# A change to a kernel

A Trainium2 kernel in Tile for eight cores. Each change is traced through the code before it is run; then its result is given, and at the end why.

## The inputs

From the reference program:

~~~python
kernel_name = 'mk_sandwich_d1_jaxref_r8_cba5d4'
~~~

The reference program's inputs, by name, type and shape, before any split over the cores:

~~~text
L0_attn_x: bfloat16 [16, 256, 256]
L0_attn_Wq_w: bfloat16 [256, 256]
L0_attn_Wdkv_w: bfloat16 [64, 256]
L0_attn_Wuk_w: bfloat16 [256, 64]
L0_attn_Wuv_w: bfloat16 [256, 64]
L0_attn_Wo_w: bfloat16 [256, 256]
L0_ffn_router_w: bfloat16 [256, 8]
L0_ffn_gate_up_w: bfloat16 [8, 256, 256]
L0_ffn_down_w: bfloat16 [8, 128, 256]
L0_ffn_shared_gate_w: bfloat16 [256, 128]
L0_ffn_shared_up_w: bfloat16 [256, 128]
L0_ffn_shared_down_w: bfloat16 [128, 256]
~~~

## The kernel

This version passes the check below. Lines that stand in the diff are not repeated here, as marked.

~~~python
import concourse.bass as bass
import concourse.tile as tile
from concourse import mybir
from contextlib import ExitStack
F32 = mybir.dt.float32
F16 = mybir.dt.float16
BF16 = mybir.dt.bfloat16
ACT = mybir.ActivationFunctionType
ALU = mybir.AluOpType
EPS = 1e-5
def input_shard_spec():
    return {"L0_attn_x": (("core_a", "core_b", "hbm"), None, None)}
def kernel(tc, ins, outs):
    nc = tc.nc
    out = outs[0]
    x_d = ins["L0_attn_x"]
    with ExitStack() as es:
        cst = es.enter_context(tc.tile_pool(name="cst", bufs=1))
        wrk = es.enter_context(tc.tile_pool(name="wrk", bufs=2))
        pss = es.enter_context(tc.tile_pool(name="pss", bufs=4, space=bass.MemoryType.PSUM))
        psc = es.enter_context(tc.tile_pool(name="psc", bufs=2, space=bass.MemoryType.PSUM))
        psy = es.enter_context(tc.tile_pool(name="psy", bufs=2, space=bass.MemoryType.PSUM))
        def bank(pool, name, dt=F32):
# ... lines 24 to 47 stand in the diff
        tri = cst.tile([128, 128], F16, name="tri")
        mhalf = cst.tile([128, 1], F32, name="mhalf")
        st_all = cst.tile([128, 16, 9], F32, name="st_all")
        zw = cst.tile([128, 512], F16, name="zw")
        nc.vector.memset(zw[:], 0.0)
        def ident(t):
            nc.vector.memset(t[:], 0.0)
            nc.gpsimd.affine_select(out=t[:], in_=t[:], compare_op=ALU.not_equal, fill=1.0, base=0, pattern=[[-1, 128]], channel_multiplier=1)
        nc.vector.memset(st_all[:], 0.0)
        nc.vector.memset(st_all[:, :, 8:9], 256.0 * EPS)
# ... lines 58 to 270 stand in the diff
~~~

## The check

Each version is built for the chip and then run in the instruction-level simulator with its race detector on. The run must end, and the outputs must be finite and agree with the reference within bounds. A version can fail by a data race, a semaphore race, a deadlock, NaN or inf, wrong values, a read of memory that it has not written, or a refusal by the build. The simulator fills memory that was never written with NaN and refuses most reads of bytes that still belong to an earlier tile. Tile gives a tile its slot at its first write; tiles of one tag take their slots in the order in which the code first writes them, while other ready work may be reordered; a deadlock over slots is found when the kernel is built.

## Change 1, to the kernel above

~~~diff
--- before.py
+++ after.py
@@ -24,24 +24,24 @@
             return pool.tile([128, 512 if dt == F32 else 1024], dt, tag="b", name=name)
         x_sb = cst.tile([128, 4, 256], BF16, name="x_sb")
         xv = x_d[:, :, :].rearrange("s (t p) c -> p (s t) c", p=128)
-        def wload(eng, name, shape, ap):
+        def wload(name, shape, ap):
             t = cst.tile(shape, BF16, name=name)
-            eng.dma_start(out=t[:], in_=ap)
+            nc.sync.dma_start(out=t[:], in_=ap)
             return t
         rows = lambda w: w[:, :].rearrange("(k p) c -> p k c", p=128)
         nc.sync.dma_start(out=x_sb[:, 0:2, :], in_=xv[:, 0:2, :])
-        wq = wload(nc.scalar, "wq", [128, 2, 256], rows(ins["L0_attn_Wq_w"]))
-        wdkv = wload(nc.sync, "wdkv", [64, 256], ins["L0_attn_Wdkv_w"][:, :])
-        wuk = wload(nc.scalar, "wuk", [128, 2, 64], rows(ins["L0_attn_Wuk_w"]))
+        wuk = wload("wuk", [128, 2, 64], rows(ins["L0_attn_Wuk_w"]))
+        wq = wload("wq", [128, 2, 256], rows(ins["L0_attn_Wq_w"]))
+        wdkv = wload("wdkv", [64, 256], ins["L0_attn_Wdkv_w"][:, :])
+        wo = wload("wo", [128, 2, 256], rows(ins["L0_attn_Wo_w"]))
+        wuv = wload("wuv", [128, 2, 64], rows(ins["L0_attn_Wuv_w"]))
         nc.sync.dma_start(out=x_sb[:, 2:4, :], in_=xv[:, 2:4, :])
-        wo = wload(nc.sync, "wo", [128, 2, 256], rows(ins["L0_attn_Wo_w"]))
-        wuv = wload(nc.sync, "wuv", [128, 2, 64], rows(ins["L0_attn_Wuv_w"]))
-        wr = wload(nc.sync, "wr", [128, 2, 8], rows(ins["L0_ffn_router_w"]))
-        wsg = wload(nc.sync, "wsg", [128, 2, 128], rows(ins["L0_ffn_shared_gate_w"]))
-        wsu = wload(nc.sync, "wsu", [128, 2, 128], rows(ins["L0_ffn_shared_up_w"]))
-        wsd = wload(nc.sync, "wsd", [128, 256], ins["L0_ffn_shared_down_w"][:, :])
-        wgu = wload(nc.sync, "wgu", [128, 8, 2, 256], ins["L0_ffn_gate_up_w"][:, :, :].rearrange("e (k p) f -> p e k f", p=128))
-        wdn = wload(nc.sync, "wdn", [128, 8, 256], ins["L0_ffn_down_w"][:, :, :].rearrange("e i d -> i e d"))
+        wr = wload("wr", [128, 2, 8], rows(ins["L0_ffn_router_w"]))
+        wsg = wload("wsg", [128, 2, 128], rows(ins["L0_ffn_shared_gate_w"]))
+        wsu = wload("wsu", [128, 2, 128], rows(ins["L0_ffn_shared_up_w"]))
+        wsd = wload("wsd", [128, 256], ins["L0_ffn_shared_down_w"][:, :])
+        wgu = wload("wgu", [128, 8, 2, 256], ins["L0_ffn_gate_up_w"][:, :, :].rearrange("e (k p) f -> p e k f", p=128))
+        wdn = wload("wdn", [128, 8, 256], ins["L0_ffn_down_w"][:, :, :].rearrange("e i d -> i e d"))
         idb = cst.tile([128, 128], BF16, name="idb")
         idh = cst.tile([128, 128], F16, name="idh")
         idf = cst.tile([128, 128], F32, name="idf")
@@ -58,213 +58,361 @@
         nc.vector.memset(mhalf[:], -0.5)
         ident(idb)
         ident(idh)
-        nc.vector.memset(tri[:], 0.0)
-        nc.gpsimd.affine_select(out=tri[:], in_=tri[:], compare_op=ALU.is_ge, fill=-60000.0, base=0, pattern=[[1, 128]], channel_multiplier=-1)
+        nc.vector.memset(tri[:], 1.0)
+        nc.gpsimd.affine_select(out=tri[:], in_=tri[:], compare_op=ALU.is_ge, fill=0.0, base=0, pattern=[[1, 128]], channel_multiplier=-1)
         ident(idf)
         ke = cst.tile([64, 2, 256], F16, name="ke")
         nc.vector.memset(ke[:], 0.0)
         v_sb = cst.tile([128, 4, 16, 17], F16, name="v_sb")
         nc.gpsimd.memset(v_sb[:, :, :, 16:17], 1.0)
         wps = bank(pss, "warm")
-        for _ in range(6):
+        for _ in range(7):
             nc.tensor.matmul(wps[:], zw[:, 0:128], zw[:], start=True, stop=True)
-        def stats(i, src, name):
+        OPS = []
+        BY = {}
+        def op(name, eng, dur, deps, fn, alloc=None, reads=(), after=(), boost=0.0):
+            o = dict(name=name, eng=eng, dur=dur, deps=list(deps), fn=fn, alloc=alloc, reads=list(reads), after=list(after), boost=boost)
+            OPS.append(o)
+            BY[name] = o
+        C = {}
+        def sb(key, shape, dt, bufs=4):
+            tag = "_".join(w for w in key.split(".") if not w.isdigit())
+            C[key] = wrk.tile(shape, dt, tag=tag, name=tag, bufs=bufs)
+            return C[key]
+        def ps(pool, key, dt=F32):
+            C[key] = bank(pool, key.replace(".", "_"), dt)
+            return C[key]
+        def copy(eng, o, i):
+            return nc.scalar.copy(o, i) if eng == "A" else nc.vector.tensor_copy(o, i)
+        def cd(eng, cols):
+            return 0.07 + cols * (0.00083 if eng == "A" else 0.00104)
+        def pe(n, cols):
+            return n * max(cols / 1900.0, 0.04) + 0.02
+        def stats(tag, i, src, src_dep, reads=(), r_out=None, boost=0.0):
             st = st_all[:, i, :]
-            mv = wrk.tile([128, 2], F32, tag="mv_" + name, name="mv_" + name, bufs=4)
-            nc.vector.bn_stats(st[:, 0:6], src)
-            nc.vector.bn_aggr(mv[:], st)
-            r = wrk.tile([128, 1], F32, tag="r_" + name, name="r_" + name, bufs=4)
-            nc.gpsimd.tensor_tensor(r[:], mv[:, 1:2], mhalf[:], ALU.pow)
-            return mv, r
-        def wT(w, name):
-            ps = bank(pss, name + "_ps", BF16)
-            t = cst.tile([128, 2, 256], BF16, name=name)
+            op(tag + ".bn", "D", 0.335, [src_dep], lambda: nc.vector.bn_stats(st[:, 0:6], src()), reads=reads, boost=boost)
+            op(tag + ".ag", "D", 0.08, [tag + ".bn"], lambda: nc.vector.bn_aggr(sb(tag + ".mv", [128, 2], F32)[:], st), boost=boost)
+            def pw():
+                r = sb(tag + ".r", [128, 1], F32)[:] if r_out is None else r_out()
+                C[tag + ".rr"] = r
+                nc.gpsimd.tensor_tensor(r, C[tag + ".mv"][:, 1:2], mhalf[:], ALU.pow)
+            op(tag + ".pw", "G", 0.51, [tag + ".ag"], pw, boost=boost + 5)
+        ARR = {"x0": 11.05, "wuk": 11.35, "wq": 11.8, "wdkv": 12.1, "wo": 12.5, "wuv": 12.9, "x1": 13.3, "wr": 13.7, "wsh": 15.0, "wgu": 18.2, "wdn": 20}
+        wqT = cst.tile([128, 2, 256], F16, name="wqT")
+        woT = cst.tile([128, 2, 256], BF16, name="woT")
+        mk = cst.tile([128, 2, 2, 256], F16, name="mk")
+        nv = cst.tile([128, 2, 256], F16, name="nv")
+        ve = cst.tile([64, 256], F16, name="ve")
+        xhT = cst.tile([128, 4, 2, 128], F16, name="xhT")
+        qT = cst.tile([128, 4, 2, 128], F16, name="qT")
+        kT = cst.tile([128, 4, 4, 128], F16, name="kT")
+        xc = cst.tile([128, 4, 256], F32, name="xc")
+        def wT(w, t, nm, eng):
+            def f():
+                p = ps(psc, nm + "T.ps", BF16)
+                for k in range(2):
+                    for o in range(2):
+                        nc.tensor.transpose(p[:, k * 256 + o * 128 : k * 256 + o * 128 + 128], w[:, o, k * 128 : (k + 1) * 128], idb[:])
+            op(nm + "T.mm", "P", pe(4, 128), [nm], f, alloc=("psc", nm + "T.ps"))
+            op(nm + "T", eng, cd(eng, 512), [nm + "T.mm"], lambda: copy(eng, t[:], C[nm + "T.ps"][:, 0:512].rearrange("p (k o) -> p k o", k=2)), reads=[nm + "T.ps"])
+        def f_ke():
+            p = ps(pss, "ke.ps")
             for k in range(2):
-                for o in range(2):
-                    nc.tensor.transpose(ps[:, k * 256 + o * 128 : k * 256 + o * 128 + 128], w[:, o, k * 128 : (k + 1) * 128], idb[:])
-            nc.scalar.copy(t[:], ps[:, 0:512].rearrange("p (k o) -> p k o", k=2))
-            return t
-        xhT = cst.tile([128, 2, 512], F16, name="xhT")
-        xc = cst.tile([128, 4, 256], F32, name="xc")
-        mx_ = []
-        def ln1(s):
-            ps = bank(psc, "xhT_ps", F16)
-            for t in range(2):
-                tt = 2 * s + t
-                mv, r = stats(tt, x_sb[:, tt, :], "ln1")
-                mx_.append(mv)
-                xh = wrk.tile([128, 256], F16, tag="xh", name="xh")
-                nc.vector.tensor_scalar(xh[:], x_sb[:, tt, :], mv[:, 0:1], r[:], ALU.subtract, ALU.mult)
+                nc.tensor.matmul(p[0:64, 0:256], wuk[:, k, :], wq[:, k, :], start=(k == 0), stop=(k == 1))
+        def f_kec(e):
+            kv = C["ke.ps"][0:64, 0:256].rearrange("l (h e s) -> l h e s", e=2, s=16)
+            nc.scalar.copy(ke[:, e, :].rearrange("l (h e s) -> l h e s", e=2, s=16)[:, :, e, :], kv[:, :, e, :])
+        op("ke.mm", "P", 0.43, ["wuk", "wq"], f_ke, alloc=("pss", "ke.ps"))
+        for e in range(2):
+            op("ke%d" % e, "A", 0.18, ["ke.mm"], lambda e=e: f_kec(e), reads=["ke.ps"])
+        wT(wq, wqT, "wq", "A")
+        def f_mk(k):
+            nc.tensor.matmul(ps(pss, "mk%d.ps" % k)[:], wdkv[:, k * 128 : (k + 1) * 128], ke[:].rearrange("l e o -> l (e o)"), start=True, stop=True)
+        for k, eng in ((0, "A"), (1, "D")):
+            op("mk%d.mm" % k, "P", 0.4, ["ke0", "ke1", "wdkv"], lambda k=k: f_mk(k), alloc=("pss", "mk%d.ps" % k))
+            op("mk%d" % k, eng, cd(eng, 512), ["mk%d.mm" % k], lambda k=k, eng=eng: copy(eng, mk[:, k], C["mk%d.ps" % k][:].rearrange("p (e o) -> p e o", e=2)), reads=["mk%d.ps" % k])
+        wT(wo, woT, "wo", "A")
+        def f_ve():
+            p = ps(psc, "ve.ps")
+            for k in range(2):
+                nc.tensor.matmul(p[0:64, 0:256], wuv[:, k, :], woT[:, k, :], start=(k == 0), stop=(k == 1))
+        op("ve.mm", "P", pe(2, 256), ["woT", "wuv"], f_ve, alloc=("psc", "ve.ps"))
+        op("ve", "A", 0.28, ["ve.mm"], lambda: nc.scalar.copy(ve[:], C["ve.ps"][0:64, 0:256]), reads=["ve.ps"])
+        def f_nv():
+            p = ps(psc, "nv.ps")
+            for k in range(2):
+                nc.tensor.matmul(p[:, k * 256 : (k + 1) * 256], wdkv[:, k * 128 : (k + 1) * 128], ve[:], start=True, stop=True)
+        op("nv.mm", "P", pe(2, 256), ["ve"], f_nv, alloc=("psc", "nv.ps"))
+        op("nv", "A", 0.48, ["nv.mm"], lambda: nc.scalar.copy(nv[:], C["nv.ps"][:].rearrange("p (k o) -> p k o", k=2)), reads=["nv.ps"])
+        def proj(tt):
+            T = "%d" % tt
+            stats("l1." + T, tt, lambda: x_sb[:, tt, :], "x%d" % (tt // 2))
+            mv = lambda: C["l1." + T + ".mv"]
+            op("xh." + T, "D", 0.256, ["l1." + T + ".pw"], lambda: nc.vector.tensor_scalar(sb("xh." + T, [128, 256], F16)[:], x_sb[:, tt, :], mv()[:, 0:1], C["l1." + T + ".rr"], ALU.subtract, ALU.mult))
+            op("xc." + T, "G", 0.9, ["l1." + T + ".ag"], lambda: nc.gpsimd.tensor_scalar(xc[:, tt, :], x_sb[:, tt, :], mv()[:, 0:1], None, ALU.subtract), after=["l1.1.pw"] if tt < 2 else ["l1.3.pw"])
+            def f_t():
+                p = ps(psc, "xhT.ps." + T, F16)
                 for k in range(2):
-                    nc.tensor.transpose(ps[:, k * 256 + t * 128 : k * 256 + t * 128 + 128], xh[:, k * 128 : (k + 1) * 128], idh[:])
-            nc.vector.tensor_copy(xhT[:, :, s * 256 : (s + 1) * 256], ps[:, 0:512].rearrange("p (k t) -> p k t", k=2))
-            for t in range(2):
-                tt = 2 * s + t
-                nc.gpsimd.tensor_scalar(xc[:, tt, :], x_sb[:, tt, :], mx_[tt][:, 0:1], None, ALU.subtract)
-        ln1(0)
-        wqT = wT(wq, "wqT")
-        wdT = cst.tile([128, 2, 64], BF16, name="wdT")
-        ps = bank(pss, "wdT_ps", BF16)
-        for k in range(2):
-            nc.tensor.transpose(ps[:, k * 64 : k * 64 + 64], wdkv[:, k * 128 : (k + 1) * 128], idb[0:64, 0:64])
-        nc.scalar.copy(wdT[:], ps[:, 0:128].rearrange("p (k o) -> p k o", k=2))
-        ps = bank(pss, "ke_ps")
-        for k in range(2):
-            nc.tensor.matmul(ps[0:64, 0:256], wuk[:, k, :], wq[:, k, :], start=(k == 0), stop=(k == 1))
-        kv = ps[0:64, 0:256].rearrange("l (h e s) -> l h e s", e=2, s=16)
-        for e in range(2):
-            nc.scalar.copy(ke[:, e, :].rearrange("l (h e s) -> l h e s", e=2, s=16)[:, :, e, :], kv[:, :, e, :])
-        ckT = cst.tile([64, 512], F16, name="ckT")
-        qT = cst.tile([128, 2, 512], F16, name="qT")
-        kT = cst.tile([128, 2, 2, 512], F16, name="kT")
-        def proj(s):
-            ts = slice(s * 256, (s + 1) * 256)
-            ps = bank(pss, "ck_ps")
-            for k in range(2):
-                nc.tensor.matmul(ps[0:64, 0:256], wdT[:, k, :], xhT[:, k, ts], start=(k == 0), stop=(k == 1))
-            nc.vector.tensor_copy(ckT[:, ts], ps[0:64, 0:256])
-            ps = bank(pss, "q_ps")
-            for g in range(2):
+                    nc.tensor.transpose(p[:, k * 128 : k * 128 + 128], C["xh." + T][:, k * 128 : (k + 1) * 128], idh[:])
+            op("xhT.mm." + T, "P", pe(2, 128), ["xh." + T], f_t, alloc=("psc", "xhT.ps." + T))
+            op("xhT." + T, "D", 0.2, ["xhT.mm." + T], lambda: nc.vector.tensor_copy(xhT[:, tt], C["xhT.ps." + T][:, 0:256].rearrange("p (k t) -> p k t", k=2)), reads=["xhT.ps." + T])
+            def f_k():
+                p = ps(psy, "k.ps." + T)
+                for eg in range(4):
+                    e, g = eg // 2, eg % 2
+                    for k in range(2):
+                        nc.tensor.matmul(p[:, eg * 128 : (eg + 1) * 128], mk[:, k, e, g * 128 : (g + 1) * 128], xhT[:, tt, k, :], start=(k == 0), stop=(k == 1))
+            def f_q():
+                p = ps(psy, "q.ps." + T)
+                for g in range(2):
+                    for k in range(2):
+                        nc.tensor.matmul(p[:, g * 128 : (g + 1) * 128], wqT[:, k, g * 128 : (g + 1) * 128], xhT[:, tt, k, :], start=(k == 0), stop=(k == 1))
+            def f_v():
+                p = ps(psy, "v.ps." + T)
                 for k in range(2):
-                    nc.tensor.matmul(ps[:, g * 256 : (g + 1) * 256], wqT[:, k, g * 128 : (g + 1) * 128], xhT[:, k, ts], start=(k == 0), stop=(k == 1))
-            nc.scalar.copy(qT[:, :, ts], ps[:].rearrange("p (g t) -> p g t", g=2))
-            for g in range(2):
-                ps = bank(pss, "k_ps")
-                for e in range(2):
-                    nc.tensor.matmul(ps[:, e * 256 : (e + 1) * 256], ke[:, e, g * 128 : (g + 1) * 128], ckT[:, ts], start=True, stop=True)
-                if g == 0:
-                    nc.vector.tensor_copy(kT[:, :, g, ts], ps[:].rearrange("p (e t) -> p e t", e=2))
+                    nc.tensor.matmul(p[:, 0:256], xhT[:, tt, k, :], nv[:, k, :], start=(k == 0), stop=(k == 1))
+            qe = "A" if tt < 2 else "D"
+            op("k.mm." + T, "P", pe(8, 128), ["xhT." + T, "mk0", "mk1"], f_k, alloc=("psy", "k.ps." + T))
+            op("k." + T, "D", 0.6, ["k.mm." + T], lambda: nc.vector.tensor_copy(kT[:, tt], C["k.ps." + T][:].rearrange("p (e t) -> p e t", e=4)), reads=["k.ps." + T])
+            op("q.mm." + T, "P", pe(4, 128), ["xhT." + T, "wqT"], f_q, alloc=("psy", "q.ps." + T))
+            op("q." + T, qe, cd(qe, 256), ["q.mm." + T], lambda: copy(qe, qT[:, tt], C["q.ps." + T][:, 0:256].rearrange("p (g t) -> p g t", g=2)), reads=["q.ps." + T])
+            op("v.mm." + T, "P", pe(2, 256), ["xhT." + T, "nv"], f_v, alloc=("psy", "v.ps." + T))
+            op("v." + T, "D", 0.335, ["v.mm." + T], lambda: nc.vector.tensor_copy(v_sb[:, tt, :, 0:16], C["v.ps." + T][:, 0:256].rearrange("p (h d) -> p h d", d=16)), reads=["v.ps." + T])
+        for tt in range(4):
+            proj(tt)
+        last = {}
+        def attn(tt):
+            s, t = tt // 2, tt % 2
+            def f_s(kb, jp):
+                if jp == 0:
+                    C["p.%d.%d" % (tt, kb)] = wrk.tile([128, 4, 4, 128], F16, tag="p", name="p", bufs=4)
+                b = [ps(pss, "s.ps.%d.%d.%d" % (tt, kb, jp * 2 + jj)) for jj in range(2)]
+                for ge in range(4):
+                    g, e = ge // 2, ge % 2
+                    for jj in range(2):
+                        j = jp * 2 + jj
+                        r = slice(32 * j, 32 * j + 32)
+                        nc.tensor.matmul(
+                            b[jj][:, ge * 128 : ge * 128 + 128], kT[r, 2 * s + kb, e * 2 + g, :], qT[r, tt, g, :],
+                            start=True, stop=True, tile_position=(32 * j, 0), skip_group_check=True,
+                        )
+            def f_e(kb, j):
+                p = C["p.%d.%d" % (tt, kb)][:, j, :, :]
+                last["exp"] = nc.scalar.activation(p, C["s.ps.%d.%d.%d" % (tt, kb, j)][:].rearrange("p (h q) -> p h q", q=128), ACT.Exp, scale=0.25)
+            def f_m(kb, j):
+                p = C["p.%d.%d" % (tt, kb)][:, j, :, :]
+                if j % 2 == 0:
+                    nc.vector.tensor_tensor(p, p, tri[:].unsqueeze(1).broadcast_to([128, 4, 128]), ALU.mult)
                 else:
-                    nc.scalar.copy(kT[:, :, g, ts], ps[:].rearrange("p (e t) -> p e t", e=2))
-        ve = cst.tile([64, 256], F16, name="ve")
-        def vproj(s):
-            ps = bank(psc, "v_ps")
-            for t in range(2):
-                nc.tensor.matmul(ps[:, t * 256 : (t + 1) * 256], ckT[:, s * 256 + t * 128 : s * 256 + t * 128 + 128], ve[:], start=True, stop=True)
-            nc.vector.tensor_copy(v_sb[:, 2 * s : 2 * s + 2, :, 0:16], ps[:].rearrange("p (t h d) -> p t h d", t=2, d=16))
-        proj(0)
-        woT = wT(wo, "woT")
-        ps = bank(pss, "ve_ps")
-        for k in range(2):
-            nc.tensor.matmul(ps[0:64, 0:256], wuv[:, k, :], woT[:, k, :], start=(k == 0), stop=(k == 1))
-        nc.vector.tensor_copy(ve[:], ps[0:64, 0:256])
-        vproj(0)
-        last_exp = [None]
-        def attn(s, t):
-            trib = tri[:].unsqueeze(1).broadcast_to([128, 4, 128])
-            pts = []
+                    nc.gpsimd.affine_select(out=p, in_=p, compare_op=ALU.is_ge, fill=0.0, base=0, pattern=[[0, 4], [1, 128]], channel_multiplier=-1)
+            def f_av(kb, j):
+                if kb == 0 and j == 0:
+                    ps(psy, "y.ps.%d" % tt)
+                yp = C["y.ps.%d" % tt]
+                for ge in range(4):
+                    h = (ge // 2) * 8 + j * 2 + ge % 2
+                    nc.tensor.matmul(yp[:, h * 17 : h * 17 + 17], C["p.%d.%d" % (tt, kb)][:, j, ge, :], v_sb[:, 2 * s + kb, h, :], start=(kb == 0 and j == 0 and ge == 0), stop=(kb == t), skip_group_check=True)
             for kb in range(t + 1):
-                p = wrk.tile([128, 4, 4, 128], F16, tag="p%d" % kb, name="p%d" % kb)
-                pts.append(p)
-                for j in range(4):
-                    ps = bank(pss, "s_ps")
-                    if kb == t:
-                        nc.tensor.matmul(ps[:].rearrange("p (e q) -> p e q", e=4), idh[:], trib, start=True, stop=False, skip_group_check=True)
-                    r = slice(32 * j, 32 * j + 32)
-                    for ge in range(4):
-                        g, e = ge // 2, ge % 2
-                        nc.tensor.matmul(
-                            ps[:, ge * 128 : ge * 128 + 128],
-                            kT[r, e, g, s * 256 + kb * 128 : s * 256 + kb * 128 + 128],
-                            qT[r, g, s * 256 + t * 128 : s * 256 + t * 128 + 128],
-                            start=(kb != t), stop=True, tile_position=(32 * j, 0), skip_group_check=True,
-                        )
-                    last_exp[0] = nc.scalar.activation(p[:, j, :, :], ps[:].rearrange("p (h q) -> p h q", q=128), ACT.Exp, scale=0.25)
-            yp = bank(psy, "y_ps")
-            for h in range(16):
-                g, j, e = h // 8, (h % 8) // 2, h % 2
-                for kb in range(t + 1):
-                    nc.tensor.matmul(yp[:, h * 17 : h * 17 + 17], pts[kb][:, j, g * 2 + e, :], v_sb[:, 2 * s + kb, h, :], start=(kb == 0), stop=(kb == t))
-            return yp
-        wcs, x2s, wTs, pbs = {}, {}, {}, {}
-        def chain(tt, yp):
-            pv = yp[:, 0:272].rearrange("p (h d) -> p h d", d=17)
-            rc = wrk.tile([128, 16, 1], F32, tag="rc", name="rc")
-            nc.vector.reciprocal(rc[:], pv[:, :, 16:17])
-            y = wrk.tile([128, 256], F32, tag="y", name="y")
-            nc.vector.tensor_tensor(y[:].rearrange("p (h d) -> p h d", d=16), pv[:, :, 0:16], rc[:].broadcast_to([128, 16, 16]), ALU.mult)
-            mv, r2 = stats(4 + tt, y[:], "ln2")
-            nc.vector.tensor_scalar(y[:], y[:], mv[:, 0:1], None, ALU.subtract)
-            wc = wrk.tile([128, 256], F32, tag="wc", name="wc", bufs=4)
-            nc.vector.scalar_tensor_tensor(wc[:], y[:], r2[:], xc[:, tt, :], ALU.mult, ALU.add)
-            ps = bank(psc, "wT_ps")
-            for k in range(2):
-                nc.tensor.transpose(ps[:, k * 128 : k * 128 + 128], wc[:, k * 128 : (k + 1) * 128], idf[:])
-            _, r3 = stats(8 + tt, wc[:], "ln3")
-            hi = wrk.tile([128, 256], F16, tag="hi", name="hi", bufs=4)
-            nc.scalar.copy(hi[:], ps[:, 0:256])
-            lo = wrk.tile([128, 256], F16, tag="lo", name="lo")
-            nc.vector.tensor_tensor(lo[:], ps[:, 0:256], hi[:], ALU.subtract)
-            lg = bank(psc, "lg_ps")
-            n = 0
-            for k in range(2):
-                for part in (hi, lo):
-                    nc.tensor.matmul(lg[:, 0:8], part[:, k * 128 : k * 128 + 128], wr[:, k, :], start=(n == 0), stop=(n == 3))
-                    n += 1
-            r3h = wrk.tile([128, 1], F32, tag="r3h", name="r3h")
-            nc.vector.tensor_scalar(r3h[:], r3[:], 0.5, None, ALU.mult)
-            pr = wrk.tile([128, 9], F16, tag="pr", name="pr")
-            nc.vector.tensor_copy(pr[:, 8:9], r3[:])
-            th = wrk.tile([128, 8], F32, tag="th", name="th")
-            nc.scalar.activation(th[:], lg[:, 0:8], ACT.Tanh, scale=r3h[:])
-            mx = wrk.tile([128, 8], F32, tag="mx", name="mx")
-            nc.vector.max(mx[:], lg[:, 0:8])
-            nc.vector.tensor_scalar(th[:], th[:], r3h[:], r3h[:], ALU.mult, ALU.add)
-            nc.vector.scalar_tensor_tensor(pr[:, 0:8], lg[:, 0:8], mx[:, 1:2], th[:], ALU.is_ge, ALU.mult)
-            pb = wrk.tile([128, 9, 128], F16, tag="pb", name="pb", bufs=4)
-            for e0, n in ((8, 1), (0, 4), (4, 4)):
-                ps = bank(psc, "pb_ps")
-                for i in range(n):
-                    nc.tensor.matmul(ps[:, i * 128 : (i + 1) * 128], pr[:, e0 + i : e0 + i + 1].broadcast_to([128, 128]), idh[:], start=True, stop=True)
-                dst, src = pb[:, e0 : e0 + n, :], ps[:, 0 : n * 128].rearrange("p (e t) -> p e t", t=128)
-                if e0 == 4:
-                    nc.vector.tensor_copy(dst, src)
-                else:
-                    nc.scalar.copy(dst, src)
-            x2 = wrk.tile([128, 256], F32, tag="x2", name="x2", bufs=4)
-            nc.gpsimd.tensor_scalar(x2[:], wc[:], mx_[tt][:, 0:1], None, ALU.add)
-            x2s[tt], wTs[tt], pbs[tt] = x2, hi, pb
-        every = cst.tile([128, 4, 8, 256], BF16, name="every")
-        def moe(tt):
-            xs = wrk.tile([128, 9, 2, 128], F16, tag="xs", name="xs")
-            wv = wTs[tt][:].rearrange("p (k t) -> p k t", k=2).unsqueeze(1)
-            for e0, n in ((8, 1), (0, 2), (2, 2), (4, 2), (6, 2)):
-                eng = nc.gpsimd if e0 in (4, 6) else nc.vector
-                eng.tensor_tensor(xs[:, e0 : e0 + n], wv.broadcast_to([128, n, 2, 128]), pbs[tt][:, e0 : e0 + n, :].unsqueeze(2).broadcast_to([128, n, 2, 128]), ALU.mult)
-            o_ps = bank(psy, "o_ps")
-            groups = ((8,), (0, 1), (2, 3), (4, 5), (6, 7))
-            for gi, grp in enumerate(groups):
-                n = len(grp)
-                ps = bank(pss, "gu_ps")
-                for i, e in enumerate(grp):
+                for jp in range(2):
+                    N = "%d.%d.%d" % (tt, kb, jp)
+                    op("s." + N, "P", 0.4, ["k.%d" % (2 * s + kb), "q.%d" % tt], lambda kb=kb, jp=jp: f_s(kb, jp), alloc=("pss", ["s.ps.%d.%d.%d" % (tt, kb, jp * 2 + jj) for jj in range(2)]), after=[last["s"]] if "s" in last else [], boost=20)
+                    last["s"] = "s." + N
+                    for jj in range(2):
+                        j = jp * 2 + jj
+                        M = "%d.%d.%d" % (tt, kb, j)
+                        op("e." + M, "A", 0.48, ["s." + N], lambda kb=kb, j=j: f_e(kb, j), reads=["s.ps." + M], boost=20)
+                        last["e"] = "e." + M
+                        pd = "e." + M
+                        if kb == t:
+                            op("m." + M, "D" if j % 2 == 0 else "G", 0.34 if j % 2 == 0 else 0.58, [pd], lambda kb=kb, j=j: f_m(kb, j), boost=5)
+                            pd = "m." + M
+                        op("av." + M, "P", 0.14, [pd, "v.%d" % (2 * s + kb)], lambda kb=kb, j=j: f_av(kb, j), alloc=("psy", "y.ps.%d" % tt) if kb == 0 and j == 0 else None, after=["av.%d.0.0" % tt] if (kb, j) != (0, 0) else ["v.mm.%d" % min(tt + 1, 3)], boost=5)
+        for tt in range(4):
+            attn(tt)
+        def chain(tt):
+            T = "%d" % tt
+            t = tt % 2
+            pv = lambda: C["y.ps." + T][:, 0:272].rearrange("p (h d) -> p h d", d=17)
+            avs = ["av.%d.%d.%d" % (tt, kb, j) for kb in range(t + 1) for j in range(4)]
+            op("rc." + T, "D", 0.17, avs, lambda: nc.vector.reciprocal(sb("rc." + T, [128, 16, 1], F32)[:], pv()[:, :, 16:17]), reads=["y.ps." + T])
+            op("y." + T, "D", 0.34, ["rc." + T], lambda: nc.vector.tensor_tensor(sb("y." + T, [128, 256], F32)[:].rearrange("p (h d) -> p h d", d=16), pv()[:, :, 0:16], C["rc." + T][:].broadcast_to([128, 16, 16]), ALU.mult), reads=["y.ps." + T])
+            stats("l2." + T, 4 + tt, lambda: C["y." + T][:], "y." + T)
+            op("yc." + T, "D", 0.263, ["l2." + T + ".ag"], lambda: nc.vector.tensor_scalar(C["y." + T][:], C["y." + T][:], C["l2." + T + ".mv"][:, 0:1], None, ALU.subtract))
+            op("wc." + T, "D", 0.4, ["yc." + T, "l2." + T + ".pw", "xc." + T], lambda: nc.vector.scalar_tensor_tensor(sb("wc." + T, [128, 256], F32)[:], C["y." + T][:], C["l2." + T + ".rr"], xc[:, tt, :], ALU.mult, ALU.add))
+            def f_t():
+                p = ps(psc, "wcT.ps." + T)
+                for k in range(2):
+                    nc.tensor.transpose(p[:, k * 128 : k * 128 + 128], C["wc." + T][:, k * 128 : (k + 1) * 128], idf[:])
+            op("wcT." + T, "P", 0.45, ["wc." + T], f_t, alloc=("psc", "wcT.ps." + T))
+            def r_out():
+                return sb("pr." + T, [128, 9], F32)[:, 8:9]
+            stats("l3." + T, 8 + tt, lambda: C["wc." + T][:], "wc." + T, r_out=r_out)
+            op("r3h." + T, "G", 0.1, ["l3." + T + ".pw"], lambda: nc.gpsimd.tensor_scalar(sb("r3h." + T, [128, 1], F32)[:], C["pr." + T][:, 8:9], 0.5, None, ALU.mult))
+            op("hi." + T, "A", 0.27, ["wcT." + T], lambda: nc.scalar.copy(sb("hi." + T, [128, 256], F16)[:], C["wcT.ps." + T][:, 0:256]), reads=["wcT.ps." + T])
+            op("lo." + T, "D", 0.34, ["hi." + T], lambda: nc.vector.tensor_tensor(sb("lo." + T, [128, 256], F16)[:], C["wcT.ps." + T][:, 0:256], C["hi." + T][:], ALU.subtract), reads=["wcT.ps." + T])
+            def f_lg():
+                lg = ps(psc, "lg.ps." + T)
+                n = 0
+                for part in (C["hi." + T], C["lo." + T]):
+                    for k in range(2):
+                        nc.tensor.matmul(lg[:, 0:8], part[:, k * 128 : k * 128 + 128], wr[:, k, :], start=(n == 0), stop=(n == 3))
+                        n += 1
+            op("lg." + T, "P", 0.25, ["hi." + T, "lo." + T, "wr"], f_lg, alloc=("psc", "lg.ps." + T))
+            lg = lambda: C["lg.ps." + T][:, 0:8]
+            op("th." + T, "A", 0.15, ["lg." + T, "r3h." + T], lambda: nc.scalar.activation(sb("th." + T, [128, 8], F32)[:], lg(), ACT.Tanh, scale=C["r3h." + T][:]), reads=["lg.ps." + T])
+            op("mx." + T, "D", 0.07, ["lg." + T], lambda: nc.vector.max(sb("mx." + T, [128, 8], F32)[:], lg()), reads=["lg.ps." + T])
+            op("tg." + T, "D", 0.19, ["th." + T], lambda: nc.vector.tensor_scalar(C["th." + T][:], C["th." + T][:], C["r3h." + T][:], C["r3h." + T][:], ALU.mult, ALU.add))
+            op("pr." + T, "D", 0.14, ["tg." + T, "mx." + T], lambda: nc.vector.scalar_tensor_tensor(C["pr." + T][:, 0:8], lg(), C["mx." + T][:, 1:2], C["th." + T][:], ALU.is_ge, ALU.mult), reads=["lg.ps." + T])
+            def f_dg(e0, n):
+                if e0 == 8:
+                    C["dg." + T] = wrk.tile([128, 9, 128], F16, tag="dg", name="dg", bufs=4)
+                nc.gpsimd.affine_select(out=C["dg." + T][:, e0 : e0 + n, :], in_=C["pr." + T][:, e0 : e0 + n].unsqueeze(2).broadcast_to([128, n, 128]), compare_op=ALU.is_equal, fill=0.0, base=0, pattern=[[0, n], [-1, 128]], channel_multiplier=1)
+            op("dg8." + T, "G", 0.25, ["l3." + T + ".pw"], lambda: f_dg(8, 1))
+            op("dg0." + T, "G", 0.55, ["pr." + T, "dg8." + T], lambda: f_dg(0, 4))
+            op("dg4." + T, "G", 0.55, ["pr." + T, "dg8." + T], lambda: f_dg(4, 4))
+            op("x2." + T, "G", 0.9, ["wc." + T], lambda: nc.gpsimd.tensor_scalar(sb("x2." + T, [128, 256], F32)[:], C["wc." + T][:], C["l1." + T + ".mv"][:, 0:1], None, ALU.add), boost=-9)
+        for tt in range(4):
+            chain(tt)
+        groups = ((8,), (0, 1), (2, 3), (4, 5), (6, 7))
+        def moe(tt, gi):
+            grp = groups[gi]
+            n = len(grp)
+            T = "%d" % tt
+            G = "%d.%d" % (tt, gi)
+            def f_gu():
+                hi = C["hi." + T]
+                p = ps(pss, "gu.ps." + G)
+                if gi == 0:
                     for half in range(2):
                         for k in range(2):
-                            w = (wsg, wsu)[half][:, k, :] if e == 8 else wgu[:, e, k, half * 128 : half * 128 + 128]
-                            nc.tensor.matmul(ps[:, (i * 2 + half) * 128 : (i * 2 + half) * 128 + 128], w, xs[:, e, k, :], start=(k == 0), stop=(k == 1))
-                gv = ps[:, 0 : n * 256].rearrange("p (i h t) -> p i h t", h=2, t=128)
-                sl = wrk.tile([128, 2, 128], F16, tag="sl", name="sl", bufs=3)
-                a = nc.scalar.activation(sl[:, 0:n, :], gv[:, :, 0, :], ACT.Silu)
-                tc.add_manual_dep(a.ins, last_exp[0].ins.name, mybir.DependencyInfo(mybir.DependencyClass.NoSync, mybir.DependencyReason.DATA), reason="table")
-                h = wrk.tile([128, 2, 128], F16, tag="h", name="h", bufs=3)
-                nc.vector.tensor_tensor(h[:, 0:n, :], gv[:, :, 1, :], sl[:, 0:n, :], ALU.mult)
+                            nc.tensor.matmul(p[:, half * 128 : half * 128 + 128], hi[:, k * 128 : k * 128 + 128], (wsg, wsu)[half][:, k, :], start=(k == 0), stop=(k == 1))
+                else:
+                    for k in range(2):
+                        nc.tensor.matmul(p[:], hi[:, k * 128 : k * 128 + 128], wgu[:, grp[0] : grp[0] + 2, k, :], start=(k == 0), stop=(k == 1))
+            op("gu." + G, "P", pe(2, 512) if n == 2 else pe(4, 128), ["hi." + T, "wgu"], f_gu, alloc=("pss", "gu.ps." + G), after=[last["s"]])
+            def f_sl(i):
+                if i == 0:
+                    C["sl." + G] = wrk.tile([128, 2, 128], F16, tag="sl", name="sl", bufs=4)
+                e = grp[i]
+                a = nc.scalar.activation(C["sl." + G][:, i, :], C["gu.ps." + G][:, i * 256 : i * 256 + 128], ACT.Silu, scale=C["pr." + T][:, e : e + 1])
+                tc.add_manual_dep(a.ins, last["exp"].ins.name, mybir.DependencyInfo(mybir.DependencyClass.NoSync, mybir.DependencyReason.DATA), reason="table")
+            pd = "l3." + T + ".pw" if gi == 0 else "pr." + T
+            for i in range(n):
+                op("sl%d." % i + G, "A", 0.25, ["gu." + G, pd], lambda i=i: f_sl(i), reads=["gu.ps." + G], after=[last["e"]] + (["sl0." + G] if i else []))
+            def f_h():
+                gv = C["gu.ps." + G][:, 0 : n * 256].rearrange("p (i h t) -> p i h t", h=2, t=128)
+                nc.vector.tensor_tensor(sb("h." + G, [128, 2, 128], F16)[:, 0:n, :], gv[:, :, 1, :], C["sl." + G][:, 0:n, :], ALU.mult)
+            op("h." + G, "D", 0.07 + n * 0.135, ["sl%d." % i + G for i in range(n)], f_h, reads=["gu.ps." + G])
+            def f_hT():
+                p = ps(psc, "hT.ps." + G)
                 for i, e in enumerate(grp):
-                    nc.tensor.matmul(o_ps[:, 0:256], h[:, i, :], wsd[:] if e == 8 else wdn[:, e, :], start=(gi == 0), stop=(e == 7))
-            mv, r = stats(12 + tt, o_ps[:, 0:256], "ln4")
-            oc = wrk.tile([128, 256], F32, tag="oc", name="oc")
-            nc.vector.tensor_scalar(oc[:], o_ps[:, 0:256], mv[:, 0:1], None, ALU.subtract)
-            ob = wrk.tile([128, 256], BF16, tag="ob", name="ob", bufs=4)
-            nc.vector.scalar_tensor_tensor(ob[:], oc[:], r[:], x2s[tt][:], ALU.mult, ALU.add)
-            return ob
+                    nc.tensor.matmul(p[:, i * 128 : i * 128 + 128], C["h." + G][:, i, :], C["dg." + T][:, e, :], start=True, stop=True)
+            op("hT.mm." + G, "P", pe(n, 128), ["h." + G, ["dg8.", "dg0.", "dg0.", "dg4.", "dg4."][gi] + T], f_hT, alloc=("psc", "hT.ps." + G))
+            he = "D" if gi == 2 else "A"
+            def f_hc():
+                copy(he, sb("hT." + G, [128, 2, 128], F16)[:, 0:n, :], C["hT.ps." + G][:, 0 : n * 128].rearrange("p (i t) -> p i t", t=128))
+            op("hT." + G, he, cd(he, n * 128), ["hT.mm." + G], f_hc, reads=["hT.ps." + G])
+            def f_dn():
+                if gi == 0:
+                    ps(psy, "o.ps." + T)
+                for i, e in enumerate(grp):
+                    nc.tensor.matmul(C["o.ps." + T][:, 0:256], C["hT." + G][:, i, :], wsd[:] if e == 8 else wdn[:, e, :], start=(gi == 0), stop=(e == 7))
+            op("dn." + G, "P", pe(n, 256), ["hT." + G, "wdn"], f_dn, alloc=("psy", "o.ps." + T) if gi == 0 else None, after=["dn.%d.%d" % (tt, gi - 1)] if gi else [])
+        for tt in range(4):
+            for gi in range(5):
+                moe(tt, gi)
+        every = cst.tile([128, 4, 8, 256], BF16, name="every")
         ov = out[:, :, :].rearrange("(r s) (t p) c -> s t p r c", s=2, p=128)
-        chain(0, attn(0, 0))
-        ln1(1)
-        proj(1)
-        vproj(1)
-        for tt in (1, 2, 3):
-            chain(tt, attn(tt // 2, tt % 2))
+        H = {}
+        def fin(tt):
+            T = "%d" % tt
+            o = lambda: C["o.ps." + T][:, 0:256]
+            stats("l4." + T, 12 + tt, o, "dn.%d.4" % tt, reads=["o.ps." + T])
+            op("oc." + T, "D", 0.39, ["l4." + T + ".ag"], lambda: nc.vector.tensor_scalar(sb("oc." + T, [128, 256], F32)[:], o(), C["l4." + T + ".mv"][:, 0:1], None, ALU.subtract), reads=["o.ps." + T])
+            op("ob." + T, "D", 0.39, ["oc." + T, "l4." + T + ".pw", "x2." + T], lambda: nc.vector.scalar_tensor_tensor(sb("ob." + T, [128, 256], BF16)[:], C["oc." + T][:], C["l4." + T + ".rr"], C["x2." + T][:], ALU.mult, ALU.add))
+            def f_send():
+                cc = H["cc"]
+                inc = cc.remote_dma_broadcast_einops(every[:, tt], C["ob." + T][:], remote_sem=cc.sems[tt], repeat="R p f -> S p R f")
+                cc.wait_inc(cc.sems[tt], inc, acquire=[every[:, tt]])
+                nc.sync.dma_start(out=ov[tt // 2, tt % 2], in_=every[:, tt])
+            op("send." + T, "G", 0.1, ["ob." + T], f_send, boost=50)
+        for tt in range(4):
+            fin(tt)
+        def schedule():
+            n = len(OPS)
+            idx = {o["name"]: i for i, o in enumerate(OPS)}
+            readers = {}
+            for o in OPS:
+                for b in o["reads"]:
+                    readers.setdefault(b, []).append(idx[o["name"]])
+            succ = [[] for _ in OPS]
+            for i, o in enumerate(OPS):
+                for d in o["deps"] + o["after"]:
+                    if d in idx:
+                        succ[idx[d]].append(i)
+            tail = [None] * n
+            def longest(i):
+                if tail[i] is None:
+                    tail[i] = OPS[i]["dur"] + 0.1 + max([longest(k) for k in succ[i]], default=0.0)
+                return tail[i]
+            prio = [longest(i) + OPS[i]["boost"] for i in range(n)]
+            end = [None] * n
+            free = {"P": 12.2, "A": 11.0, "D": 10.1, "G": 11.1}
+            rings = {"pss": ([["warm"]], 4), "psc": ([], 2), "psy": ([], 2)}
+            left = set(range(n))
+            order = []
+            def ready(i):
+                o = OPS[i]
+                t = 0.0
+                for d in o["deps"]:
+                    if d in ARR:
+                        t = max(t, ARR[d])
+                        continue
+                    k = idx[d]
+                    if end[k] is None:
+                        return None
+                    t = max(t, end[k] + (0.14 if OPS[k]["eng"] != o["eng"] else 0.05))
+                for d in o["after"]:
+                    if end[idx[d]] is None:
+                        return None
+                    t = max(t, end[idx[d]] - (OPS[idx[d]]["dur"]))
+                if o["alloc"]:
+                    got, size = rings[o["alloc"][0]]
+                    keys = o["alloc"][1] if isinstance(o["alloc"][1], list) else [o["alloc"][1]]
+                    for m in range(len(keys)):
+                        pos = len(got) + m - size
+                        if pos >= len(got):
+                            return None
+                        if pos >= 0:
+                            for rd in readers.get(got[pos] if isinstance(got[pos], str) else "", []):
+                                if end[rd] is None:
+                                    return None
+                                t = max(t, end[rd] + 0.14)
+                return t
+            while left:
+                best = {}
+                for i in left:
+                    t = ready(i)
+                    if t is None:
+                        continue
+                    e = OPS[i]["eng"]
+                    best.setdefault(e, []).append((max(t, free[e]), i))
+                assert best, [OPS[i]["name"] for i in left]
+                e = min(best, key=lambda e: min(best[e])[0])
+                t0 = min(best[e])[0]
+                st, i = max((c for c in best[e] if c[0] <= t0 + 0.12), key=lambda c: prio[c[1]])
+                left.discard(i)
+                end[i] = st + OPS[i]["dur"]
+                free[e] = end[i]
+                if OPS[i]["alloc"]:
+                    k = OPS[i]["alloc"][1]
+                    rings[OPS[i]["alloc"][0]][0].extend(k if isinstance(k, list) else [k])
+                order.append((st, len(order), i))
+            return [(st, OPS[i]) for st, _, i in sorted(order)]
+        plan = schedule()
         with tc.collective(replica_groups=[list(range(8))], shared_outs=[every[:]], sems=4) as ccx:
-            for tt in range(4):
-                ob = moe(tt)
-                inc = ccx.remote_dma_broadcast_einops(every[:, tt], ob[:], remote_sem=ccx.sems[tt], repeat="R p f -> S p R f")
-                ccx.wait_inc(ccx.sems[tt], inc, acquire=[every[:, tt]])
-                nc.sync.dma_start(out=ov[tt // 2, tt % 2], in_=every[:, tt])
+            H["cc"] = ccx
+            ET = mybir.EngineType
+            with tc.manual_schedule(engines={ET.PE, ET.Activation, ET.DVE, ET.Pool}):
+                for _, o in plan:
+                    o["fn"]()
~~~

### Trace

1. The diff, hunk by hunk.
- Loads: every `wload` goes on `nc.sync`, in a new order; the `cst` tiles keep their shapes.
- `tri` becomes 1/0 instead of 0/-60000, and there are seven warm matmuls instead of six.
- New machinery: `op`, `C`, `sb` (tag from the key's non-digit words, `bufs=4`), `ps`, `schedule`.
- Projections: `mk` and `nv` fold Wdkv into the key and value weights. `ckT` and `wdT` go; `xhT`, `qT`, `kT` are indexed by token tile.
- Attention: the mask is applied after Exp, on Vector or GpSimd. `y.ps` has one `start`.
- Chain and MoE: tokens now sit on the output partitions, the gate is the Silu scale, and `dg` is a diagonal used to transpose and scale.
- Tail: sends are plan operations inside the collective and `manual_schedule`.

2. Loads. Each name (`wuk`, `wq`, `wdkv`, `wo`, `wuv`, `wr`, `wsg`, `wsu`, `wsd`, `wgu`, `wdn`) is still written by one DMA into its own tile, and `x_sb` in two halves. `ARR` holds only estimates; Tile's own dependencies order the reads.

3. Does the algebra of `mk` hold? `f_mk` gives wdkv[:, k-block].T @ ke, a [128, 512] result laid out (e o). `f_k` takes `mk[:, k, e, g*128:...]` as stationary and contracts c over k, so block eg = e*2+g is ke.T·wdkv·xh. `f_s` reads `kT[r, 2 * s + kb, e * 2 + g, :]`, the same index. `ke` is zeroed, then both parities are written, and `mk*.mm` depends on `ke0` and `ke1`. For values, `nv` = wdkv.T @ ve, and `f_v` gives tokens × 256, copied to `v_sb[..., 0:16]`. Column 16 is the earlier memset of 1. Consistent.

4. Several groups share a bank in `f_k`, `f_q`, `f_lg` and group 0 of `f_gu`. Each group runs start to stop before the next begins. The Trainium skill's PSUM page says `first_mm` clears bits and not data, so finished columns survive.

5. Is `y.ps` safe with a single start? `start=(kb == 0 and j == 0 and ge == 0)` is on columns 0:17 only. That page says the clear covers the whole 2 KiB bank over the written quadrants; M is 128, so all four. Head 1 then finds clear bits and overwrites; with t=1 the kb=1 pass adds. The start must be issued first: all other `av` carry `after=["av.%d.0.0" % tt]`, they share engine P, and `free[e]` makes later starts strictly later. The tile is created in that same first call. Closed, columns 0:272 all written before `rc`, which depends on every `av`.

6. Score banks. `f_s` interleaves row tiles j and j+1, but `b[jj]` gives each its own bank. Per bank, four matmuls of 128 columns fill 512 fp32, exactly 2 KiB. Row tiles never share a live bank.

7. Mask. `tri` keeps 1.0 where q - p >= 0, with p the key. The GpSimd form has pattern `[[0, 4], [1, 128]]`, multiplier -1, the same condition, on SBUF. Only kb == t is masked. `av` depends on `m` there. A zero product needs finite exp in fp16; the unmasked scores are LayerNorm projections scaled by 0.25, and the diagonal block's admitted scores already passed through the same fp16 exp, so overflow is improbable though not proved.

8. Chain. `l3.pw` creates `pr` and writes column 8; `pr` writes 0:8 after `tg` and `mx`. `r3h`, `dg8` read column 8 after `.pw`. `dg` keeps pr where p - j == 0, else 0, a diagonal. `dg0`/`dg4` wait for `dg8`, which creates the tile. GpSimd operands (`pr`, `dg`, `wc`, `xc`, `mv`) are all SBUF; no PSUM access by GpSimd.

9. MoE values. Previously: silu(p·g)·(p·u). Now `gu` gives tokens × features; Silu has `scale=C["pr." + T][:, e : e + 1]`, fp32 per partition, giving silu(p·g); `h` multiplies raw u; `hT` = h.T @ diag(p) restores p. Unselected experts have p = 0, giving 0. For pairs, rhs `wgu[:, grp[0] : grp[0] + 2, k, :]` is [128, 2, 256] against a [128, 512] output: 512 elements each, order (expert, gate/up), and `f_sl` reads i*256. Is the differing rank refused? No printed line shows a shape rule; the streaming counts agree. This stays a residual risk. `dn` runs in group order by `after`, start at gi 0, stop at e 7.

10. Does the plan emit writers before readers? `ready` returns at least a dependency's end, and sorting is on start time with order as tie-break, so yes. PSUM allocations all run on P, whose starts rise, so ring order equals emission order. An allocation needs the readers of the tile `size` places earlier scheduled. Every key has readers (`ke.ps`, `y.ps`, `lg.ps`, `hT.ps`, `o.ps` and so on); the warm entry has none and needs none.

11. Could the planner stall on `assert best`? psy: `y.0` after `v.mm.1`, `y.1` after `v.mm.2`, `y.2` and `y.3` after `v.mm.3`. An open `y` needs only its scores, masks and earlier v tiles: likely no new psy tile. An open `o` needs `gu` (pss) and `hT` (psc), and `gu` comes after the last score operation, so k and q are done. pss: `gu` waits on `pr`, whose path uses psc only. psc: every tile is freed by copies that need no psc tile, `lg` included. No cycle.

12. The wrk rings are not modelled. Tag `p` has six tiles on four slots: if the tiles are freed in order, the fifth, `p.3.0`, needs `p.0.0` freed by `av.0.0.*`, and the sixth needs `p.1.0`. Eight score pairs at about 0.96 of Exp precede `p.3.0`, roughly 7.7 after the first; `nv` finishes near the first Exp since Activation is nearly idle while k.0 is formed, so `av.0` goes well before. `sl` lives inside its `gu` bank's life, at most four. `h` lives to `hT.mm`; a stall needs four waiting h, for example on one unready `dg` with later `gu` ahead on P. `dg0` and `dg4` cost 0.55 each after `pr`, so this looks unlikely. Other sb tags have four tiles on four slots, `hT` being drained by `dn`.

13. Sends. `sems[tt]` differ per tile, and each wait names its own increment; `every[:, tt]` regions are disjoint. All cores run the same plan, so each reaches send tt with its data produced earlier. `C["ob"]` is written by the dependency. The collective's internal ordering is not printed.

14. PSUM is 4+2+2 = 8 banks, as before. New SBUF tiles are small. The riskiest new access is the one-start accumulation of `y.ps`, closed by the `after=["av.%d.0.0" % tt]` line and the bank-wide clear. What remains is untracked slot order for `h`/`p` and the rank of the `gu` operand. The forecast is a pass, with deadlock the next likeliest result.

Verdict before the run: it passes the check (chance of passing: 77 in 100).

### Result

The version deadlocked.

~~~text
concourse.bass_interp.DeadlockException: Deadlock detected!
Tile p_437 (needed by I-450, InstActivation from kernel.py::201) is waiting for a slot of tag 'p' (without tag= or offset=, a tile's tag is its name) of pool 'wrk' (bufs=4); all of that tag's slots are held by p_276, p_324, p_365, p_407.
Tile s_ps_3_1_0_465 (needed by I-467, InstMatmult from kernel.py::195) is waiting for a slot of tag 'b' of pool 'pss' (bufs=4); all of that tag's slots are held by s_ps_3_0_0_438, s_ps_3_0_1_439, s_ps_3_0_2_452, s_ps_3_0_3_453.
If the tiles on a line above must be live at the same time, raise bufs= for their tag or give some of them another tag.
Core 0, ins I-462, InstActivation from kernel.py::201 deadlocked waiting for instruction I-450, InstActivation from kernel.py::201 to start in instruction I-462
Core 0, ins I-463, InstActivation from kernel.py::201 deadlocked waiting for instruction I-462, InstActivation from kernel.py::201 to start in instruction I-463
Core 0, ins I-468, InstMatmult from kernel.py::195 deadlocked waiting for instruction I-467, InstMatmult from kernel.py::195 to start in instruction I-468
Core 0, ins I-469, InstMatmult from kernel.py::195 deadlocked waiting for instruction I-468, InstMatmult from kernel.py::195 to start in instruction I-469
Core 0, ins I-471, InstMatmult from kernel.py::195 deadlocked waiting for instruction I-467, InstMatmult from concourse/kernel
~~~

## Trying a fix

Step 12 counted six `p` tiles on four slots but trusted estimated times. `p_437`, created just before `s_ps_3_0_0_438`, is the fifth; Exp I-450 is its first write. Slots go back only after `av` matmuls. Exps I-462 and I-463 queue behind I-450, so `s_ps_3_0_0_438` to `s_ps_3_0_3_453` stay held, and I-467 waits for `s_ps_3_1_0_465`, blocking TensorE. The `av` matmuls that would free `p_276` are likely behind it; the message is cut before showing them. Change 1 gave all `p` tiles one tag with `bufs=4`, while `schedule` models only PSUM rings and boosts scores by 20 against 5 for `av`. The fixed order needs six `p` slots. Tags `h` and `hT` repeat the slip: twenty tiles each, four unmodelled slots, freed by TensorE. `sl` is bounded by its four `gu` banks.

~~~diff
--- before.py
+++ after.py
@@ -186,5 +186,5 @@
             def f_s(kb, jp):
                 if jp == 0:
-                    C["p.%d.%d" % (tt, kb)] = wrk.tile([128, 4, 4, 128], F16, tag="p", name="p", bufs=4)
+                    C["p.%d.%d" % (tt, kb)] = wrk.tile([128, 4, 4, 128], F16, tag="p", name="p", bufs=6)
                 b = [ps(pss, "s.ps.%d.%d.%d" % (tt, kb, jp * 2 + jj)) for jj in range(2)]
                 for ge in range(4):
@@ -302,5 +302,5 @@
             def f_h():
                 gv = C["gu.ps." + G][:, 0 : n * 256].rearrange("p (i h t) -> p i h t", h=2, t=128)
-                nc.vector.tensor_tensor(sb("h." + G, [128, 2, 128], F16)[:, 0:n, :], gv[:, :, 1, :], C["sl." + G][:, 0:n, :], ALU.mult)
+                nc.vector.tensor_tensor(sb("h." + G, [128, 2, 128], F16, bufs=20)[:, 0:n, :], gv[:, :, 1, :], C["sl." + G][:, 0:n, :], ALU.mult)
             op("h." + G, "D", 0.07 + n * 0.135, ["sl%d." % i + G for i in range(n)], f_h, reads=["gu.ps." + G])
             def f_hT():
@@ -311,5 +311,5 @@
             he = "D" if gi == 2 else "A"
             def f_hc():
-                copy(he, sb("hT." + G, [128, 2, 128], F16)[:, 0:n, :], C["hT.ps." + G][:, 0 : n * 128].rearrange("p (i t) -> p i t", t=128))
+                copy(he, sb("hT." + G, [128, 2, 128], F16, bufs=20)[:, 0:n, :], C["hT.ps." + G][:, 0 : n * 128].rearrange("p (i t) -> p i t", t=128))
             op("hT." + G, he, cd(he, n * 128), ["hT.mm." + G], f_hc, reads=["hT.ps." + G])
             def f_dn():
~~~

Six slots for six `p` tiles, and twenty for twenty `h` and `hT` tiles, leave no slot wait on these tags; the PSUM waits are those the planner models. The added space is 8 KiB for `p` and 8 KiB each for `h` and `hT` per partition, for a total near 150 KiB, below about 208 KiB. Values are unchanged. What remains is a hidden fault in the untested numerics or the collective, since this version never ran to its end. Chance of passing: 85 in 100.

The patched version passed the check.

The run confirms that wider rings end the deadlock for the check; the patched version was not run on a chip. The patch cures the fault and keeps the change, giving up SBUF space. "The fixed order needs six `p` slots" is not shown: there are six tiles, and five slots were not tried. The total of "near 150 KiB" is high: the printed SBUF tiles of the patched version add up to about 140 KiB per partition. The `h` and `hT` hunks were not run alone, so their need is not proven.

## Why change 1 failed

The rule comes from the check's slot rule together with the engine order that `tc.manual_schedule` fixes: unless another slot of the tag comes free, the work that frees a tile's slot must not be ordered behind anything that blocks behind the tile waiting for it. Before the change, the code wrote each tile's `yp` matmuls before the next `attn` call, used tags `p0` and `p1` with the pool's two slots each, and did not fix the engine order with `tc.manual_schedule`.

On a chip. The build stops while the instructions are being ordered, so no program exists and nothing reaches a chip.

The trace in hindsight. Step 12 went wrong. It found the pair, "the fifth, `p.3.0`, needs `p.0.0` freed", then closed it with "`nv` finishes near the first Exp since Activation is nearly idle". That was assumed. The printed operations put `ke0`, `ke1`, `wqT`, `mk0`, `woT`, `ve` and `nv` on engine "A", and `k.0` itself waits for three of them.

The `woT`, `ve` and `nv` copies carry no boost, and the planner takes the highest `prio` among starts within 0.12. `av.0` also needs `v.0`, hence `nv`, and follows `v.mm.1`. A delay was thus possible from the printed lines. The message shows that it exceeded the slack: `p_276`, the first `p` tile, is still held when `p_437` waits, so "so `av.0` goes well before" was false too.

Step 11's "No cycle" holds only for the PSUM rings. Its "`gu` waits on `pr`" is wrong as written: `gu` depends on `hi` and `wgu`, and it is the Silu operations reading its bank that wait for `pr`, or for `l3.pw` in group 0. Step 12 also says that the other `sb` tags have four tiles, but `hT` has twenty, like `h`. Its bound on `sl` stands, and neither run shows a stall on `h` or `hT`. The patched version passed with the `wgu` operand of step 9 as it was, so the differing rank is not refused. Step 4 has a harmless slip: the four matmuls of `f_lg` are one accumulation group, not several.

To carry over. When a change fixes engine order with its own planner, list every tile tag with more tiles than `bufs` that the planner's rings omit. For each, show by position in the queues, not by estimated times, that the freeing reads precede anything that can block behind the new tile, or that a ring which is modelled bounds the live tiles, as the four `gu` banks bound `sl`.
